# A change to a kernel

A Trainium2 kernel in raw Bass. Each change is traced through the code before it is run; then its result is given, and at the end why.

## The inputs

From the reference program:

~~~python
kernel_name = 'mk_seq_preln_d1_jaxref_r8_f338ad'
_drawn_inputs = setup_inputs
def setup_inputs(seed: int=0):
    np.random.seed(seed)
    _w = jnp.asarray
    def _L0_attn_setup():
        import jax, jax.numpy as jnp
        import numpy as np
        B, S, E, H, D = (4, 256, 128, 16, 64)
        def _large_negative_number(dtype):
            return jnp.asarray(-0.7 * jnp.finfo(dtype).max, dtype=dtype)
        key = jax.random.key(seed)
        k1, k2, k3 = jax.random.split(key, 3)
        x = jax.random.normal(k1, (B, S, E), dtype=jnp.float32)
        qkv_w = jax.random.normal(k2, (E, H, 3 * D), dtype=jnp.float32) * (1.0 / np.sqrt(E))
        qkv_b = jnp.zeros((H, 3 * D), dtype=jnp.float32)
        out_w = jax.random.normal(k3, (H, D, E), dtype=jnp.float32) * (1.0 / np.sqrt(H * D))
        out_b = jnp.zeros((E,), dtype=jnp.float32)
        return {'x': x, 'qkv_w': qkv_w, 'qkv_b': qkv_b, 'out_w': out_w, 'out_b': out_b}
    _L0_attn_in = _L0_attn_setup()
    def _L0_ffn_setup():
        import jax, jax.numpy as jnp
        import numpy as np
        TOP_K = 2
        def _ffn(x, gw, uw, dw):
            return jax.nn.silu(x @ gw.T) * (x @ uw.T) @ dw.T
        key = jax.random.key(seed)
        ks = jax.random.split(key, 8)
        w = lambda k, shape: jax.random.normal(k, shape, jnp.float32) * 0.02
        return dict(x=jax.random.normal(ks[0], (4, 256, 128), jnp.float32), gate_w=w(ks[1], (8, 128)), expert_gate=w(ks[2], (8, 352, 128)), expert_up=w(ks[3], (8, 352, 128)), expert_down=w(ks[4], (8, 128, 352)), shared_gate=w(ks[5], (352, 128)), shared_up=w(ks[6], (352, 128)), shared_down=w(ks[7], (128, 352)))
    _L0_ffn_in = _L0_ffn_setup()
    _d = {'L0_attn_x': _L0_attn_in['x'], 'L0_attn_qkv_w': _L0_attn_in['qkv_w'], 'L0_attn_qkv_b': _L0_attn_in['qkv_b'], 'L0_attn_out_w': _L0_attn_in['out_w'], 'L0_attn_out_b': _L0_attn_in['out_b'], 'L0_ffn_gate_w': _L0_ffn_in['gate_w'], 'L0_ffn_expert_gate': _L0_ffn_in['expert_gate'], 'L0_ffn_expert_up': _L0_ffn_in['expert_up'], 'L0_ffn_expert_down': _L0_ffn_in['expert_down'], 'L0_ffn_shared_gate': _L0_ffn_in['shared_gate'], 'L0_ffn_shared_up': _L0_ffn_in['shared_up'], 'L0_ffn_shared_down': _L0_ffn_in['shared_down']}
    _x0 = _d['L0_attn_x']
    _d['L0_attn_x'] = jax.random.normal(jax.random.fold_in(jax.random.key(seed), 1), (1, 2048, 128), dtype=_x0.dtype)
    del _x0
    return _d
def setup_inputs(seed=0):
    import zlib
    import numpy as np
    out = dict(_drawn_inputs(seed))
    spreads = {'L0_attn_qkv_b': (0.0, 0.1), 'L0_attn_out_b': (0.0, 0.1)}
    factors = {'L0_ffn_gate_w': 8.0,
     'L0_ffn_expert_gate': 8.0,
     'L0_ffn_expert_up': 8.0,
     'L0_ffn_expert_down': 8.0,
     'L0_ffn_shared_gate': 5.962,
     'L0_ffn_shared_up': 5.923,
     'L0_ffn_shared_down': 5.963}
    for name, (base, spread) in spreads.items():
        noise = np.random.default_rng([zlib.crc32(name.encode()), seed]).standard_normal(out[name].shape)
        drawn = base * np.exp(spread * noise) if base else spread * noise
        out[name] = jnp.asarray(drawn.astype(out[name].dtype))
    for name, factor in factors.items():
        out[name] = (out[name] * factor).astype(out[name].dtype)
    return out
~~~

## The kernel

This version passes the check below. Parts that the changes do not touch are left out, as marked.

~~~python
# ... lines 1 to 3 stand in the diff
F32, F32R = mybir.dt.float32, mybir.dt.float32r
F16, BF16, U32 = mybir.dt.float16, mybir.dt.bfloat16, mybir.dt.uint32
ALU, ACT = mybir.AluOpType, mybir.ActivationFunctionType
AX_X = mybir.AxisListType.X
P = 128
T = 2048
BLK = 512
NB = T // BLK
NT = T // P
H, D = 16, 64
# ... lines 14 to 16 left out
NG = len(GROUPS)
PRING, STRING, BGRING = 5, 2, 3
LAG = 3
EPS = 1e-5
NEG = -1.0e30
P_SCALE_LN = 2.772588722239781
F, FC = 352, 3
EXPERTS = 8
SHARED = EXPERTS
STEPS = NB * FC
# ... lines 27 to 33 stand in the diff
SPLIT_SLOT = 5
def ends_block(n):
    b, p = GROUPS[n]
    return p == 2 * b + 1
def max_width(t, c):
    return min(BLK, P * (t + 1) - BLK * c)
# ... lines 40 to 50 stand in the diff
        if n == MAX_TO:
            return False
        slots[n].append(task)
        used += vector_time(task)
    return True
def background(h):
    i, s = divmod(h, 2)
    slots = [[] for _ in range(NG)]
    if s == 0 and i:
        slots[ATT_LAST[0]].append(("att_t", i - 1, 3))
        slots[ATT_LAST[1]].append(("att_y", i - 1, 3))
    if s == 1:
        for b in range(NB - 1):
            slots[ATT_SLOTS[b][0]].append(("att_t", i, b))
            slots[ATT_SLOTS[b][1]].append(("att_y", i, b))
# ... lines 66 to 77 stand in the diff
                taken[n] += 0.6
# ... lines 79 to 92 stand in the diff
NUMBER = {t: k for k, t in enumerate(TASKS)}
BG_TOTAL = len(TASKS)
assert len(NUMBER) == BG_TOTAL
def wait(eng, sem, value):
    if not isinstance(value, int) or value > 0:
        eng.wait_ge(sem, value)
def layer_kernel(nc, x_tok, x_t, qkv_w, qk_bias_in, v_bias, out_w, out_bias, gate_w_t, ffn_w, out_t):
    ctx = ExitStack()
    with ctx:
        def sb(name, shape, dtype):
            return ctx.enter_context(nc.sbuf_tensor(name, shape, dtype))
        def psum(name, shape, dtype):
            return ctx.enter_context(nc.psum_tensor(name, shape, dtype))
        def sem(name):
            return ctx.enter_context(nc.semaphore(name))
        res = sb("res", [P, T], F32)
# ... lines 109 to 111 left out
        q_hihi = [sb(f"q_hihi{s}", [P, T], F32R) for s in range(2)]
        k_lohi = [sb(f"k_lohi{s}", [P, T], F32R) for s in range(2)]
        q_lo_shift = [sb(f"q_lo_shift{s}", [P, T], F32R) for s in range(2)]
        k_hi_one = [sb(f"k_hi_one{s}", [P, T], F32R) for s in range(2)]
        v_parts = [sb(f"v_parts{s}", [P, 2, NT, VW], F16) for s in range(2)]
        prob = sb("prob", [P, PRING, 2 * BLK], F32)
        p_hi = sb("p_hi", [P, PRING, 2 * BLK], F16)
        p_lo = sb("p_lo", [P, PRING, 2 * BLK], F16)
        row_max = sb("row_max", [P, NT, NB], F32)
        neg_max = sb("neg_max", [P, NT], F32)
# ... lines 122 to 129 stand in the diff
        att_lo = sb("att_lo", [P, BLK], F32R)
        w_raw = [sb(f"w_raw{s}", [P, 2, 3 * D], F32) for s in range(2)]
        w_hi = [sb(f"w_hi{s}", [P, 2, 2 * D], F32R) for s in range(2)]
        w_lo = [sb(f"w_lo{s}", [P, 2, 2 * D], F32R) for s in range(2)]
        qk_bias = [sb(f"qk_bias{s}", [P, 2], F32) for s in range(2)]
        vb = sb("vb", [P, PAIRS], F32)
        wo_all = sb("wo_all", [P, PAIRS, P], F32)
        wo_hi = [sb(f"wo_hi{s}", [P, P], F32R) for s in range(2)]
        wo_lo = [sb(f"wo_lo{s}", [P, P], F32R) for s in range(2)]
        obias = sb("obias", [P, 1], F32)
# ... lines 140 to 149 stand in the diff
        gate_w = sb("gate_w", [P, EXPERTS], F32)
        lg = sb("lg", [P, NT, EXPERTS], F32)
        lg_max = sb("lg_max", [P, NT, 1], F32)
        pr = sb("pr", [P, NT, EXPERTS], F32)
        pr_sum = sb("pr_sum", [P, NT, 1], F32)
# ... lines 155 to 157 left out
        top_w = sb("top_w", [P, NT, 2], F32)
        wsum = sb("wsum", [P, NT, 1], F32)
        iota8 = sb("iota8", [P, 1, EXPERTS], F32)
        hot = sb("hot", [P, 2, NT, EXPERTS], F32)
        comb = sb("comb", [P, NT, EXPERTS], F32)
# ... lines 163 to 172 stand in the diff
        w_tok = attn[:, :, :].rearrange("p a b -> p (a b)")
        comb_t = w_tok[0:EXPERTS, :]
        comb_dram = nc.dram_tensor("comb_dram", [EXPERTS, T], F32, kind="Internal").ap()
        st = psum("st", [P, STRING, 2, BLK], F32)
        bg = psum("bg", [P, BGRING, BLK], F32)
# ... lines 178 to 181 left out
        x_landed = [sem(f"x_landed{b}") for b in range(NB)]
        small_landed = sem("small_landed")
        w_landed = [sem(f"w_landed{s}") for s in range(2)]
        wo_landed, wo_hi_ready, wo_lo_ready = sem("wo_landed"), sem("wo_hi_ready"), sem("wo_lo_ready")
        w_hi_ready, w_lo_ready = sem("w_hi_ready"), sem("w_lo_ready")
        consts, pool_self, masks_ready = sem("consts"), sem("pool_self"), sem("masks_ready")
        one_rows = sem("one_rows")
        ones_ready, eps_ready = sem("ones_ready"), sem("eps_ready")
        bias_sum_ready, res_bias_ready = sem("bias_sum_ready"), sem("res_bias_ready")
# ... lines 191 to 196 stand in the diff
        res_ready = sem("res_ready")
        st_ready, exp_done = sem("st_ready"), sem("exp_done")
        p_lo_ready = sem("p_lo_ready")
        p_used, rden_ready, attn_ready = sem("p_used"), sem("rden_ready"), sem("attn_ready")
        bg_ready, bg_drained = sem("bg_ready"), sem("bg_drained")
        qk_hi_ready, k_hi_landed = sem("qk_hi_ready"), sem("k_hi_landed")
        q_hi_landed = [sem(f"q_hi_landed{b}") for b in range(NB)]
        k_lo_landed = [sem(f"k_lo_landed{b}") for b in range(NB)]
        v_hi_ready = sem("v_hi_ready")
        neg_max_ready, shift_landed = sem("neg_max_ready"), sem("shift_landed")
        att_hi_ready = sem("att_hi_ready")
        logits_ready, router_max, router, router_exp, comb_ready = sem("logits_ready"), sem("router_max"), sem("router"), sem("router_exp"), sem("comb_ready")
        comb_t_ready, comb_t_copied, comb_stored = sem("comb_t_ready"), sem("comb_t_copied"), sem("comb_stored")
        e_landed = [sem(f"e_landed{s}") for s in range(2)]
        w_tok_landed, xw_ready, xw_hi_ready, xw_lo_ready = sem("w_tok_landed"), sem("xw_ready"), sem("xw_hi_ready"), sem("xw_lo_ready")
        e_hi_ready, e_lo_ready = sem("e_hi_ready"), sem("e_lo_ready")
        gu_ready, silu_done, h_ready = sem("gu_ready"), sem("silu_done"), sem("h_ready")
        h_hi_ready, h_lo_ready, down_done = sem("h_hi_ready"), sem("h_lo_ready"), sem("down_done")
        out_copied_act, out_copied_dve, out_stored = sem("out_copied_act"), sem("out_copied_dve"), sem("out_stored")
        N_CONST = 5
# ... lines 217 to 219 left out
        def blk(b):
            return slice(b * BLK, (b + 1) * BLK)
        def tile(t):
            return slice(t * P, (t + 1) * P)
        def drained(task):
            return NUMBER[task] + 1
# ... lines 226 to 236 left out
        def _(sp):
            def pair_weights(i):
                s = i % 2
                sp.dma_start(w_raw[s][:], qkv_w[:, 2 * i:2 * i + 2, :]).then_inc(w_landed[s], 16)
                sp.dma_start(qk_bias[s][:], qk_bias_in[i, :, :]).then_inc(w_landed[s], 16)
            x_rows = x_tok.rearrange("(t p) d -> p t d", p=P)
            for b in range(NB):
                sp.dma_start(attn[:, 4 * b:4 * b + 4, :], x_rows[:, 4 * b:4 * b + 4, :]).then_inc(x_landed[b], 16)
                if b == 0:
                    pair_weights(0)
            sp.dma_start(wo_all[:], out_w.rearrange("(i p) e -> p i e", p=P)).then_inc(wo_landed, 16)
            sp.dma_start(vb[:], v_bias).then_inc(wo_landed, 16)
            sp.dma_start(obias[:], out_bias).then_inc(small_landed, 16)
            sp.dma_start(gate_w[:], gate_w_t).then_inc(small_landed, 16)
            sp.dma_start(res[:], x_t).then_inc(res_landed, 16)
            pair_weights(1)
            def spread_head(h):
                s = h % 2
                def copy_q_hi(b):
                    sp.wait_ge(qk_hi_ready, h * NB + b + 1)
                    for rows in (slice(0, D), slice(D, P)):
                        sp.dma_start(q_hihi[s][rows, blk(b)].bitcast(F32), k_lohi[s][0:D, blk(b)].bitcast(F32)
                                     ).then_inc(q_hi_landed[b], 16)
                def copy_k_lo(b):
                    sp.wait_ge(q_hi_landed[b], (h + 1) * 32)
                    sp.wait_ge(bg_drained, drained(("qk", h, b)))
                    sp.dma_start(k_lohi[s][0:D, blk(b)].bitcast(F32), q_lo_shift[s][D:P, blk(b)].bitcast(F32)
                                 ).then_inc(k_lo_landed[b], 16)
                copy_q_hi(0)
# ... lines 266 to 279 stand in the diff
                    sp.wait_ge(st_ready, h * NG + 1)
                    pair_weights(i + 1)
                if h + 1 < H:
                    spread_head(h + 1)
# ... lines 284 to 288 left out
            sp.wait_ge(comb_t_copied, 4)
            sp.dma_start(comb_dram, comb_t).then_inc(comb_stored, 16)
            sp.wait_ge(comb_stored, 16)
            def body(p, s, first, last):
                if last:
                    return
                if not first:
                    sp.wait_ge(xw_ready, p * NB)
# ... lines 297 to 300 left out
                sp.wait_ge(e_hi_ready, p + 1)
                sp.wait_ge(e_lo_ready, p + 1)
                expert_weights(p + 2, s, p + 1)
            passes(sp, body)
            for b in range(NB):
                done = (out_copied_act, out_copied_dve)[b % 2]
                sp.wait_ge(done, b // 2 + 1)
                sp.dma_start(out_t[:, blk(b)], xn[:, blk(b)]).then_inc(out_stored, 16)
            sp.wait_ge(out_stored, 16 * NB)
        @block.gpsimd
        def _(pool):
            nc.gpsimd.memset(ones_mean[:], 1.0 / P).then_inc(ones_ready, 1)
            nc.gpsimd.memset(ident[:], 0.0).then_inc(pool_self, 1)
            pool.wait_ge(pool_self, 1)
            nc.gpsimd.affine_select(out=ident[:], in_=ident[:], compare_op=ALU.not_equal, fill=1.0, base=0,
# ... lines 316 to 325 stand in the diff
            for s in range(2):
                nc.gpsimd.memset(v_parts[s][:, :, :, D:D + 1], 1.0).then_inc(consts, 1)
            nc.gpsimd.memset(row_max[:], -3.0e38).then_inc(consts, 1)
            nc.gpsimd.iota(iota8[:, 0, :], pattern=[[1, EXPERTS]], base=0, channel_multiplier=0,
                           allow_small_or_imprecise_dtypes=True).then_inc(consts, 1)
            def split_pair_weights(i):
                pool.wait_ge(w_hi_ready, i + 1)
                nc.gpsimd.tensor_tensor(w_lo[i % 2][:], w_raw[i % 2][:, :, 0:2 * D], w_hi[i % 2][:], ALU.subtract
                                        ).then_inc(w_lo_ready, 1)
            def split_out_weights(i):
                pool.wait_ge(wo_hi_ready, i + 1)
# ... lines 337 to 352 stand in the diff
                pool.wait_ge(exp_done, G + 1)
                ring = n % PRING
                a = prob[:, ring].rearrange("p (k c) -> p k c", k=2)[:, :, lo:hi]
                b = p_hi[:, ring].rearrange("p (k c) -> p k c", k=2)[:, :, lo:hi]
                o = p_lo[:, ring].rearrange("p (k c) -> p k c", k=2)[:, :, lo:hi]
                nc.gpsimd.tensor_tensor(o, a, b, ALU.subtract).then_inc(p_lo_ready, 1)
            for h in range(H):
# ... lines 360 to 365 stand in the diff
                        split_out_weights(i + 1)
            def expert_lo(p, s):
                pool.wait_ge(e_hi_ready, p + 1)
                nc.gpsimd.tensor_tensor(e_lo[s][:, 0:3 * FC * P], e_raw[s][:], e_hi[s][:, 0:3 * FC * P],
                                        ALU.subtract).then_inc(e_lo_ready, 1)
            def weighted_input(p, b):
                if b == 0:
                    pool.wait_ge(w_tok_landed, p * 16 + 16)
                wait(pool, xw_lo_ready, p * NB + b - 1)
# ... lines 375 to 394 left out
        def _(act):
# ... lines 396 to 399 left out
            def first_hi(b):
                act.wait_ge(ln_turned, b + 1)
                nc.scalar.copy(xn_hi[:, blk(b)], mean_bank[b]).then_inc(xn_hi_ready, 1)
            def first_copy(b):
                act.wait_ge(xn_lo_ready, b + 1)
                nc.scalar.copy(xn[:, blk(b)], mean_bank[b]).then_inc(xn_ready, 1)
# ... lines 406 to 412 stand in the diff
                nc.scalar.activation(std[:, 4 * b:4 * b + 4], y_bank[b][:, 0:4], ACT.Sqrt, bias=eps[:]
                                     ).then_inc(ln_std, 1)
            def second_norm():
                for b in range(NB):
                    act.wait_ge(ln_centered, b + 1)
                    nc.scalar.activation(sq[:, blk(b)], xn[:, blk(b)], ACT.Square).then_inc(ln_sq, 1)
# ... lines 419 to 421 left out
                for b in range(NB):
                    act.wait_ge(xn_ready, NB + b + 1)
                    nc.scalar.copy(xn_hi[:, blk(b)], xn[:, blk(b)]).then_inc(xn_hi_ready, 1)
            def split_pair_weights(i):
                act.wait_ge(w_landed[i % 2], (i // 2 + 1) * 32)
                nc.scalar.copy(w_hi[i % 2][:], w_raw[i % 2][:, :, 0:2 * D]).then_inc(w_hi_ready, 1)
            def split_out_weights(i):
                act.wait_ge(wo_landed, 32)
                nc.scalar.copy(wo_hi[i % 2][:], wo_all[:, i, :]).then_inc(wo_hi_ready, 1)
            def exps(h, n):
                G = h * NG + n
                lo, hi = columns(n)
                act.wait_ge(st_ready, G + 1)
                wait(act, p_used, G - PRING + 1)
                src = st[:, n % STRING, :, lo:hi]
                o32 = prob[:, n % PRING].rearrange("p (k c) -> p k c", k=2)[:, :, lo:hi]
                o16 = p_hi[:, n % PRING].rearrange("p (k c) -> p k c", k=2)[:, :, lo:hi]
                nc.scalar.activation(o32, src, ACT.Exp, bias=p_bias[:], scale=D ** -0.5)
                nc.scalar.activation(o16, src, ACT.Exp, bias=p_bias[:], scale=D ** -0.5).then_inc(exp_done, 1)
# ... lines 441 to 447 stand in the diff
            first_deviation(0)
            first_deviation(1)
# ... lines 450 to 459 left out
            first_qk_hi(2)
            first_copy(2)
# ... lines 462 to 468 stand in the diff
                    exps(h, n)
                    if n == SPLIT_SLOT and s == 0 and i + 1 < PAIRS:
                        split_pair_weights(i + 1)
                    if n == SPLIT_SLOT and s == 1 and i + 1 < PAIRS:
                        split_out_weights(i + 1)
            def expert_hi(p, s, landed):
                act.wait_ge(e_landed[s], landed)
                nc.scalar.copy(e_hi[s][:, 0:3 * FC * P], e_raw[s][:]).then_inc(e_hi_ready, 1)
# ... lines 477 to 480 left out
            for b in range(NB):
                act.wait_ge(comb_t_ready, 1)
                nc.scalar.copy(comb_t[:, blk(b)], mean_bank[b][0:EXPERTS, :]).then_inc(comb_t_copied, 1)
            def hidden_hi(Q, q):
                act.wait_ge(h_ready, Q + 1)
                wait(act, down_done, Q - HRING + 1)
                nc.scalar.copy(h_hi[q % HRING], h32[q % HRING]).then_inc(h_hi_ready, 1)
            def body(p, s, first, last):
                for q in range(STEPS):
# ... lines 490 to 496 left out
                    if q == 2:
                        wait(act, down_done, p * STEPS)
                        expert_hi(p + 1, 1 - s, e_count(p, s))
                    if 3 <= q < 3 + NB:
                        b = q - 3
                        act.wait_ge(xw_ready, p * NB + b + 1)
                        nc.scalar.copy(xw_hi[1 - s][:, blk(b)], xw32[:, b % 2]).then_inc(xw_hi_ready, 1)
# ... lines 504 to 507 left out
            for b in (0, 2):
                act.wait_ge(down_done, 8 * STEPS + FC * (b + 1))
                nc.scalar.copy(xn[:, blk(b)], y_bank[b]).then_inc(out_copied_act, 1)
        @block.vector
        def _(dve):
            def first_stats(b):
# ... lines 514 to 518 left out
                for t in range(4 * b, 4 * b + 4):
                    mv = nc.vector.bn_aggr(mean_var[:, t, :], stats[:, t, :])
                mv.then_inc(ln_mean_var, 1)
# ... lines 522 to 527 stand in the diff
                                        ).then_inc(xn_lo_ready, 1)
            def normal(b):
                dve.wait_ge(ln_spread, b + 1)
                nc.vector.tensor_tensor(xn[:, blk(b)], xn[:, blk(b)], mean_bank[b], ALU.mult).then_inc(xn_ready, 1)
# ... lines 532 to 537 left out
            def second_norm():
# ... lines 539 to 542 left out
                for b in range(NB):
                    dve.wait_ge(ln_std, b + 1)
                    nc.vector.reciprocal(rstd[:, 4 * b:4 * b + 4], std[:, 4 * b:4 * b + 4]).then_inc(ln_rstd, 1)
# ... lines 546 to 549 left out
            def background_task(task):
                k = NUMBER[task]
                bank = bg[:, k % BGRING]
                dve.wait_ge(bg_ready, k + 1)
                if task[0] == "qk":
                    h, b = task[1:]
                    s, i = h % 2, h // 2
# ... lines 557 to 568 stand in the diff
                    quad = bank.rearrange("p (t h c) -> p h t c", t=4, h=2)
                    nc.vector.tensor_copy(v_quad(i % 2, q, 0, D), quad).then_inc(v_hi_ready, 1)
                    dve.wait_ge(v_hi_ready, i * 4 + q + 1)
                    nc.vector.tensor_tensor(v_quad(i % 2, q, D + 1, VW), quad, v_quad(i % 2, q, 0, D), ALU.subtract
# ... lines 573 to 586 stand in the diff
                    nc.vector.tensor_copy(att_hi[:], bank).then_inc(att_hi_ready, 1)
                    dve.wait_ge(att_hi_ready, i * NB + b + 1)
# ... lines 589 to 594 stand in the diff
                B, s = h * NB + b, h % 2
                dve.wait_ge(p_used, h * NG + n + 1)
                nc.vector.reciprocal(rden[:, B % 2], pv4[:, :, D:D + 1]).then_inc(rden_ready, 1)
                dve.wait_ge(rden_ready, B + 1)
                nc.vector.tensor_tensor(attn[:, 4 * b:4 * b + 4, s * D:(s + 1) * D], pv4[:, :, 0:D],
                                        rden[:, B % 2].broadcast_to([P, 4, D]), ALU.mult).then_inc(attn_ready, 1)
            for s in range(2):
                nc.vector.memset(k_hi_one[s][D:D + 1, :].bitcast(F32), 1.0).then_inc(one_rows, 1)
# ... lines 603 to 628 stand in the diff
                    if ends_block(m) and (h or m < n):
                        normalise(h if m < n else h - 1, m)
                    for task in SLOTS[h][n]:
                        background_task(task)
# ... lines 633 to 643 left out
            nc.vector.tensor_reduce(lg_max[:, :, 0], logits, AX_X, ALU.max).then_inc(router_max, 1)
# ... lines 645 to 685 left out
        def _(pe):
# ... lines 687 to 690 left out
            def turn_rows(b):
                pe.wait_ge(ln_rows, b + 1)
                for t in range(4):
                    mm = nc.tensor.transpose(mean_bank[b][:, tile(t)], attn[:, 4 * b + t, :], ident[:])
                mm.then_inc(ln_turned, 1)
            def second_norm():
# ... lines 697 to 699 left out
                for b in range(NB):
                    pe.wait_ge(ln_sq, b + 1)
                    for t in range(4):
                        mm = nc.tensor.matmul(y_bank[b][:, t:t + 1], sq[:, tile(4 * b + t)], ones_mean[:, 0:1],
                                              start=True, stop=True)
                    mm.then_inc(ln_var, 1)
                for b in range(NB):
                    pe.wait_ge(ln_rstd, b + 1)
                    for t in range(4 * b, 4 * b + 4):
                        mm = nc.tensor.matmul(mean_bank[b][:, tile(t % 4)], rstd[:, t:t + 1].broadcast_to([P, P]),
                                              ident[:], start=True, stop=True)
                    mm.then_inc(ln_spread, 1)
            def background_task(task):
                k = NUMBER[task]
                bank = bg[:, k % BGRING]
                wait(pe, bg_drained, k - BGRING + 1)
                if task[0] == "qk":
# ... lines 717 to 720 left out
                    mm3(bank, w_hi[ws][:, s], w_lo[ws][:, s], xn_hi[:, blk(b)], xn_lo[:, blk(b)], True, True
                        ).then_inc(bg_ready, 1)
                elif task[0] == "v":
                    i, q = task[1:]
                    pe.wait_ge(w_landed[i % 2], (i // 2 + 1) * 32)
                    for r in range(4):
                        mm = nc.tensor.matmul(bank[:, tile(r)], xn[:, tile(4 * q + r)], w_raw[i % 2][:, :, 2 * D:3 * D],
                                              start=True, stop=True)
                    mm.then_inc(bg_ready, 1)
                elif task[0] == "max":
                    h, t, c = task[1:]
                    s = h % 2
# ... lines 733 to 752 stand in the diff
                    for r in range(4):
                        mm = nc.tensor.transpose(bank[:, tile(r)], attn[:, 4 * b + r, :], ident[:])
                    mm.then_inc(bg_ready, 1)
                elif task[0] == "att_y":
                    i, b = task[1:]
                    pe.wait_ge(wo_lo_ready, i + 1)
                    pe.wait_ge(bg_drained, drained(("att_t", i, b)))
                    mm3(bank, wo_hi[i % 2][:], wo_lo[i % 2][:], att_hi[:], att_lo[:], True, True).then_inc(bg_ready, 1)
            def scores(h, n, k):
                G, s = h * NG + n, h % 2
                b, p = GROUPS[n]
# ... lines 764 to 772 stand in the diff
                diagonal = kt >= 4 * b
                nc.tensor.matmul(out, k_lohi[s][:, tile(kt)], q_hihi[s][:, q], start=True, stop=False)
                mm = nc.tensor.matmul(out, k_hi_one[s][0:D + 1, tile(kt)], q_lo_shift[s][0:D + 1, q],
                                      start=False, stop=not diagonal)
                if diagonal:
                    j = kt - 4 * b
                    mm = nc.tensor.matmul(st[:, n % STRING, k, tile(j)], ident_r[:], mask_cols_r[:],
                                          start=False, stop=True)
                if k == 1:
                    mm.then_inc(st_ready, 1)
            def p_times_v(h, n, k):
                b, p = GROUPS[n]
                B, (i, s) = h * NB + b, divmod(h, 2)
                if k == 0:
                    if i == 0:
                        pe.wait_ge(bg_drained, drained(("v", 0, p // 2)))
                    elif n == 0 and s == 0:
                        pe.wait_ge(bg_drained, drained(("v", i, 3)))
                    if p == 0:
                        wait(pe, attn_ready, B)
                    pe.wait_ge(p_lo_ready, h * NG + n + 1)
                kt = 2 * p + k
                v = v_parts[i % 2][:, s, kt]
                for j in range(max(0, kt - 4 * b), 4):
                    out = pv4[:, j, :]
                    cols = slice(k * BLK + j * P, k * BLK + (j + 1) * P)
# ... lines 799 to 802 left out
                    mm = nc.tensor.matmul(out, p_lo[:, n % PRING, cols], v[:, 0:D + 1],
                                          start=False, stop=(kt == 4 * b + j), skip_group_check=True)
                if k == 1:
                    mm.then_inc(p_used, 1)
            pe.wait_ge(ones_ready, 2)
            for b in range(NB):
                turn_rows(b)
                if b > 1:
                    pe.wait_ge(xn_lo_ready, b - 1)
                    background_task(PROLOGUE[b - 2])
# ... lines 813 to 825 stand in the diff
            pe.wait_ge(res_bias_ready, 1)
            for h in range(H):
                for n in range(NG):
                    for task in SLOTS[h][n][0:1]:
                        background_task(task)
# ... lines 831 to 845 left out
            pe.wait_ge(bg_drained, BG_TOTAL)
            second_norm()
            pe.wait_ge(xn_ready, 2 * NB)
            for t in range(NT):
                mm = nc.tensor.matmul(st[:, 0, 0, t * EXPERTS:(t + 1) * EXPERTS], xn[:, tile(t)], gate_w[:],
# ... lines 851 to 853 left out
            for t in range(NT):
                mm = nc.tensor.transpose(mean_bank[t // 4][0:EXPERTS, tile(t % 4)], comb[:, t, :], ident[:])
# ... lines 856 to 889 left out
def kernel(L0_attn_x, L0_attn_qkv_w, L0_attn_qkv_b, L0_attn_out_w, L0_attn_out_b, L0_ffn_gate_w,
# ... lines 891 to 895 left out
    def rows(*parts):
# ... lines 897 to 907 left out
    bias = np.asarray(L0_attn_qkv_b)
# ... lines 909 to 921 left out
    args = [nc.dram_tensor(n, a.shape, mybir.dt.from_np(a.dtype), kind="ExternalInput").ap()
            for n, a in arrays.items()]
    args.append(nc.dram_tensor("out_t", (P, T), F32, kind="ExternalOutput").ap())
# ... lines 925 to 927 left out
~~~

## The check

Each version is built for the chip and then run in the instruction-level simulator with its race detector on. The run must end, and the outputs must be finite and agree with the reference within bounds. A version can fail by a data race, a semaphore race, a deadlock, NaN or inf, wrong values, a read of memory that it has not written, or a refusal by the build. The simulator fills memory that was never written with NaN and refuses most reads of bytes that still belong to an earlier tile. The race detector takes semaphore waits and drains, with what follows from them, as order. Queue order serves between TensorE's matmuls and transposes, except in the row-tile case below; on another engine it does not order a compute instruction's write after an earlier compute instruction's read, whatever the distance. It also counts as data races, when nothing orders them, two engines on one PSUM bank and 32-partition quadrant, reads included; two matmuls from different row tiles of one tiling mode into one bank and quadrant; and two Pool instructions in which different Q7 cores both read or both write the same 16 partitions, the cores being counted from each operand's start partition. A wait on an engine's compute instruction covers its earlier compute instructions. Most reads of SBUF or PSUM bytes last written under another tensor's name are refused, padding included.

## Change 1, to the kernel above

~~~diff
--- before.py
+++ after.py
@@ -1,3 +1,4 @@
+import itertools
 from contextlib import ExitStack
 import concourse.bass as bass
 from concourse import mybir
@@ -27,7 +28,10 @@
 HRING = 4
 FLAG = 3
 V_SLOTS = ((8, 13), (5, 12))
-V_FIRST = (0, 2, 4, 7)
+V_FIRST = (0, 3, 8, 12)
+QK_FIRST = (1, 2, 4, 6)
+MAX_FIRST = ((0, 3), (1, 3), (2, 3), (3, 3), (4, 2), (5, 4), (6, 3), (7, 4), (8, 3))
+SHIFT_FIRST = (4, 9)
 ATT_SLOTS = ((6, 8), (10, 12), (16, 18))
 ATT_LAST = (4, 6)
 MAX_FROM, MAX_TO, SHIFT_SLOT = 4, 18, 18
@@ -40,11 +44,11 @@
 def vector_time(task):
     if task[0] == "max":
         return 0.17 + max_width(task[2], task[3]) / 960.0
-    return {"qk": 1.4, "v": 1.4, "att_t": 1.4, "att_y": 0.7, "shift": 0.5}[task[0]]
-def max_tasks(h):
-    return [("max", h, t, c) for t in range(NT) for c in range((t + 4) // 4)]
-def fill(slots, tasks, room):
-    n, used = MAX_FROM, 0.0
+    return {"qk": 1.4, "v": 1.4, "att_t": 1.4, "att_y": 0.7, "shift": 0.5, "first_shift": 0.5}[task[0]]
+def max_tasks(h, blocks=range(NB)):
+    return [("max", h, t, c) for b in blocks for t in range(4 * b, 4 * b + 4) for c in range(b + 1)]
+def fill(slots, tasks, room, n):
+    used = 0.0
     for task in tasks:
         while n < MAX_TO and used + 0.5 * vector_time(task) > room[n]:
             n, used = n + 1, 0.0
@@ -66,12 +70,18 @@
     if h == 0:
         for q in range(4):
             slots[V_FIRST[q]].append(("v", 0, q))
+        tasks = iter(max_tasks(0, (2, 3)))
+        for n, count in MAX_FIRST:
+            slots[n].extend(itertools.islice(tasks, count))
     if i + 1 < PAIRS:
         for k in range(2):
             slots[V_SLOTS[s][k]].append(("v", i + 1, 2 * s + k))
     if h + 1 < H:
         for b in range(NB):
-            slots[b].append(("qk", h + 1, b))
+            slots[b if h else QK_FIRST[b]].insert(0, ("qk", h + 1, b))
+        if h == 0:
+            for b in (2, 3):
+                slots[SHIFT_FIRST[b - 2]].insert(0, ("first_shift", b))
         taken = [sum(map(vector_time, slot)) for slot in slots]
         for n in range(NG):
             if ends_block((n - LAG - 1) % NG):
@@ -79,14 +89,15 @@
         level = 1.5
         while True:
             trial = [list(slot) for slot in slots]
-            if fill(trial, max_tasks(h + 1), [max(level - x, 0.1) for x in taken]):
+            if fill(trial, max_tasks(h + 1), [max(level - x, 0.1) for x in taken],
+                    MAX_FROM if h else SHIFT_FIRST[1]):
                 break
             level += 0.02
         slots = trial
         slots[SHIFT_SLOT].insert(0, ("shift", h + 1))
     return slots
 PROLOGUE = [("qk", 0, b) for b in range(NB)]
-PROLOGUE += max_tasks(0) + [("shift", 0)]
+PROLOGUE += max_tasks(0, (0,)) + [("first_shift", 0)] + max_tasks(0, (1,)) + [("first_shift", 1)]
 TAIL = [("att_t", PAIRS - 1, 3), ("att_y", PAIRS - 1, 3)]
 SLOTS = [background(h) for h in range(H)]
 TASKS = PROLOGUE + [t for slots in SLOTS for slot in slots for t in slot] + TAIL
@@ -122,8 +133,6 @@
         shift_row = sb("shift_row", [NT, P], F32R)
         std = sb("std", [P, NT], F32)
         rstd = sb("rstd", [P, NT], F32)
-        stats = sb("stats", [P, NT, 6], F32)
-        mean_var = sb("mean_var", [P, NT, 2], F32)
         attn = sb("attn", [P, NT, 2 * D], F32)
         rden = sb("rden", [P, 2, 4, 1], F32)
         att_hi = sb("att_hi", [P, BLK], F32R)
@@ -140,10 +149,9 @@
         res_bias = sb("res_bias", [P, 1], F32)
         ones_mean = sb("ones_mean", [P, P], F32)
         ident = sb("ident", [P, P], F32)
-        mask_rows = sb("mask_rows", [P, P], F32)
+        mask_wide = sb("mask_wide", [P, BLK], F32)
         mask_cols = sb("mask_cols", [P, P], F32)
         ident_r = sb("ident_r", [P, P], F32R)
-        mask_rows_r = sb("mask_rows_r", [P, P], F32R)
         mask_cols_r = sb("mask_cols_r", [P, P], F32R)
         eps = sb("eps", [P, 1], F32)
         p_bias = sb("p_bias", [P, 1], F32)
@@ -163,10 +171,13 @@
         xw32 = sb("xw32", [P, 2, BLK], F32)
         e_raw = [sb(f"e_raw{s}", [P, 3 * FC * P], F32) for s in range(2)]
         h_lo = sb("h_lo", [P, HRING, BLK], F32R)
+        stats = e_raw[1][:, 0:6 * NT].rearrange("p (t c) -> p t c", c=6)
+        mean_var = e_raw[1][:, 6 * NT:8 * NT].rearrange("p (t c) -> p t c", c=2)
         sq = prob[:, 0:2, :].rearrange("p a b -> p (a b)")
         pflat = prob[:, :, :].rearrange("p a b -> p (a b)")
         silu = [pflat[:, k * BLK:(k + 1) * BLK] for k in range(HRING)]
         h32 = [pflat[:, (HRING + k) * BLK:(HRING + k + 1) * BLK] for k in range(HRING)]
+        masked = [xw32[:, 0], xw32[:, 1], e_raw[0][:, 0:BLK]]
         e_hi, e_lo = k_hi_one, q_lo_shift
         h_hi = [t[:, 3 * FC * P:3 * FC * P + BLK] for t in e_hi + e_lo]
         xw_hi, xw_lo = q_hihi, k_lohi
@@ -191,6 +202,10 @@
         ln_stats, ln_mean_var, ln_rows, ln_turned = sem("ln_stats"), sem("ln_mean_var"), sem("ln_rows"), sem("ln_turned")
         first_std, first_rstd = sem("first_std"), sem("first_rstd")
         res_landed = sem("res_landed")
+        first_k_landed = [sem(f"first_k_landed{b}") for b in range(NB)]
+        first_one_landed = [sem(f"first_one_landed{b}") for b in range(NB)]
+        first_max_ready = sem("first_max_ready")
+        first_shift_landed = [sem(f"first_shift_landed{b}") for b in range(NB)]
         ln_mean, ln_centered, ln_sq, ln_var = sem("ln_mean"), sem("ln_centered"), sem("ln_sq"), sem("ln_var")
         ln_std, ln_rstd, ln_spread, xn_ready = sem("ln_std"), sem("ln_rstd"), sem("ln_spread"), sem("xn_ready")
         xn_hi_ready, xn_lo_ready = sem("xn_hi_ready"), sem("xn_lo_ready")
@@ -266,14 +281,41 @@
                 for b in range(1, NB):
                     copy_q_hi(b)
                     copy_k_lo(b - 1)
+                    if h == 1 and b == 1:
+                        first_shift(2)
                 sp.dma_start(k_hi_one[s][0:D, :].bitcast(F32), k_lohi[s][D:P, :].bitcast(F32)).then_inc(k_hi_landed, 16)
                 copy_k_lo(NB - 1)
+                if h == 1:
+                    first_shift(3)
                 for b in range(NB):
                     sp.wait_ge(k_lo_landed[b], (h + 1) * 16)
                 sp.wait_ge(bg_drained, drained(("shift", h)))
                 sp.dma_start(q_lo_shift[s][D:D + 1, :].bitcast(F32),
                              shift_row[:, :].bitcast(F32)).then_inc(shift_landed, 16)
-            spread_head(0)
+            def first_spread(b):
+                sp.wait_ge(qk_hi_ready, b + 1)
+                for rows in (slice(0, D), slice(D, P)):
+                    sp.dma_start(q_hihi[0][rows, blk(b)].bitcast(F32), k_lohi[1][0:D, blk(b)].bitcast(F32)
+                                 ).then_inc(q_hi_landed[b], 16)
+                sp.dma_start(k_lohi[0][D:P, blk(b)].bitcast(F32), k_lohi[1][D:P, blk(b)].bitcast(F32)
+                             ).then_inc(first_k_landed[b], 16)
+                sp.wait_ge(bg_drained, drained(("qk", 0, b)))
+                sp.dma_start(k_lohi[0][0:D, blk(b)].bitcast(F32), q_lo_shift[0][D:P, blk(b)].bitcast(F32)
+                             ).then_inc(k_lo_landed[b], 16)
+                sp.dma_start(k_hi_one[0][0:D, blk(b)].bitcast(F32), k_lohi[1][D:P, blk(b)].bitcast(F32)
+                             ).then_inc(first_one_landed[b], 16)
+            def first_shift(b):
+                sp.wait_ge(k_lo_landed[b], 16)
+                sp.wait_ge(bg_drained, drained(("first_shift", b)))
+                sp.dma_start(q_lo_shift[0][D:D + 1, blk(b)].bitcast(F32),
+                             h_lo[0:4, b, 0:P].bitcast(F32)).then_inc(first_shift_landed[b], 16)
+            for b in range(NB):
+                first_spread(b)
+            first_shift(0)
+            first_shift(1)
+            for b in range(NB):
+                sp.wait_ge(first_k_landed[b], 16)
+                sp.wait_ge(first_one_landed[b], 16)
             for h in range(H):
                 i, s = divmod(h, 2)
                 if s == 0 and 0 < i < PAIRS - 1:
@@ -316,10 +358,11 @@
                                     pattern=[[-1, P]], channel_multiplier=1).then_inc(ones_ready, 1)
             nc.gpsimd.memset(eps[:], EPS).then_inc(eps_ready, 1)
             nc.gpsimd.memset(p_bias[:], P_SCALE_LN).then_inc(consts, 1)
-            nc.gpsimd.memset(mask_rows[:], 0.0).then_inc(pool_self, 1)
+            nc.gpsimd.memset(mask_wide[:], 0.0).then_inc(pool_self, 1)
             nc.gpsimd.memset(mask_cols[:], 0.0).then_inc(pool_self, 1)
             pool.wait_ge(pool_self, 3)
-            nc.gpsimd.affine_select(out=mask_rows[:], in_=mask_rows[:], compare_op=ALU.is_ge, fill=NEG, base=0,
+            nc.gpsimd.affine_select(out=mask_wide[:, BLK - P:BLK], in_=mask_wide[:, BLK - P:BLK],
+                                    compare_op=ALU.is_ge, fill=NEG, base=0,
                                     pattern=[[-1, P]], channel_multiplier=1).then_inc(masks_ready, 1)
             nc.gpsimd.affine_select(out=mask_cols[:], in_=mask_cols[:], compare_op=ALU.is_ge, fill=NEG, base=0,
                                     pattern=[[1, P]], channel_multiplier=-1).then_inc(masks_ready, 1)
@@ -337,16 +380,7 @@
                 nc.gpsimd.tensor_tensor(wo_lo[i % 2][:], wo_all[:, i, :], wo_hi[i % 2][:], ALU.subtract
                                         ).then_inc(wo_lo_ready, 1)
             split_pair_weights(0)
-            for b in range(NB):
-                pool.wait_ge(first_rstd, b + 1)
-                for t in range(4 * b, 4 * b + 4):
-                    row = nc.gpsimd.tensor_scalar(attn[:, t, :], attn[:, t, :], mean_var[:, t, 0:1], rstd[:, t:t + 1],
-                                                  ALU.subtract, ALU.mult)
-                row.then_inc(ln_rows, 1)
             split_out_weights(0)
-            pool.wait_ge(res_bias_ready, 1)
-            pool.wait_ge(res_landed, 16)
-            nc.gpsimd.tensor_scalar(res[:], res[:], res_bias[:, 0:1], None, ALU.add).then_inc(res_ready, 1)
             def p_low(h, n):
                 G = h * NG + n
                 lo, hi = columns(n)
@@ -360,6 +394,10 @@
                 i, s = divmod(h, 2)
                 for n in range(NG):
                     p_low(h, n)
+                    if h == 0 and n == SPLIT_SLOT:
+                        pool.wait_ge(res_bias_ready, 1)
+                        pool.wait_ge(res_landed, 16)
+                        nc.gpsimd.tensor_scalar(res[:], res[:], res_bias[:, 0:1], None, ALU.add).then_inc(res_ready, 1)
                     if n == SPLIT_SLOT and s == 0 and i + 1 < PAIRS:
                         split_pair_weights(i + 1)
                     if n == SPLIT_SLOT and s == 1 and i + 1 < PAIRS:
@@ -406,7 +444,7 @@
             def first_qk_hi(b):
                 k = NUMBER[("qk", 0, b)]
                 act.wait_ge(bg_ready, k + 1)
-                nc.scalar.activation(k_lohi[0][:, blk(b)], bg[:, k % BGRING], ACT.Identity, bias=qk_bias[0][:, 0:1]
+                nc.scalar.activation(k_lohi[1][:, blk(b)], bg[:, k % BGRING], ACT.Identity, bias=qk_bias[0][:, 0:1]
                                      ).then_inc(qk_hi_ready, 1)
             def deviation(b):
                 act.wait_ge(ln_var, b + 1)
@@ -441,7 +479,6 @@
             act.wait_ge(ones_ready, 2)
             nc.scalar.copy(ident_r[:], ident[:]).then_inc(consts, 1)
             act.wait_ge(masks_ready, 2)
-            nc.scalar.copy(mask_rows_r[:], mask_rows[:]).then_inc(consts, 1)
             nc.scalar.copy(mask_cols_r[:], mask_cols[:]).then_inc(consts, 1)
             split_pair_weights(0)
             act.wait_ge(eps_ready, 1)
@@ -462,7 +499,7 @@
             first_qk_hi(3)
             first_copy(3)
             split_out_weights(0)
-            act.wait_ge(consts, N_CONST + 3)
+            act.wait_ge(consts, N_CONST + 2)
             for h in range(H):
                 i, s = divmod(h, 2)
                 for n in range(NG):
@@ -522,6 +559,12 @@
             def first_reciprocal(b):
                 dve.wait_ge(first_std, b + 1)
                 nc.vector.reciprocal(rstd[:, 4 * b:4 * b + 4], std[:, 4 * b:4 * b + 4]).then_inc(first_rstd, 1)
+            def first_rows(b):
+                dve.wait_ge(first_rstd, b + 1)
+                for t in range(4 * b, 4 * b + 4):
+                    row = nc.vector.tensor_scalar(attn[:, t, :], attn[:, t, :], mean_var[:, t, 0:1], rstd[:, t:t + 1],
+                                                  ALU.subtract, ALU.mult)
+                row.then_inc(ln_rows, 1)
             def first_low(b):
                 dve.wait_ge(xn_hi_ready, b + 1)
                 nc.vector.tensor_tensor(xn_lo[:, blk(b)], mean_bank[b], xn_hi[:, blk(b)], ALU.subtract
@@ -557,12 +600,16 @@
                     bias = qk_bias[i % 2][:, s:s + 1]
                     if b == 0:
                         dve.wait_ge(w_landed[i % 2], (i // 2 + 1) * 32)
+                    hi = k_lohi[s] if h else k_lohi[1]
+                    if h == 1:
+                        dve.wait_ge(q_hi_landed[b], 32)
+                        dve.wait_ge(first_k_landed[b], 16)
+                        dve.wait_ge(first_one_landed[b], 16)
                     if h:
-                        nc.vector.tensor_scalar(k_lohi[s][:, blk(b)], bank, bias, None, ALU.add
-                                                ).then_inc(qk_hi_ready, 1)
+                        nc.vector.tensor_scalar(hi[:, blk(b)], bank, bias, None, ALU.add).then_inc(qk_hi_ready, 1)
                     dve.wait_ge(qk_hi_ready, h * NB + b + 1)
                     nc.vector.scalar_tensor_tensor(out=q_lo_shift[s][:, blk(b)], in0=bank, scalar=bias,
-                                                   in1=k_lohi[s][:, blk(b)].bitcast(F32), op0=ALU.add,
+                                                   in1=hi[:, blk(b)].bitcast(F32), op0=ALU.add,
                                                    op1=ALU.subtract).then_inc(bg_drained, 1)
                 elif task[0] == "v":
                     i, q = task[1:]
@@ -573,14 +620,27 @@
                                             ).then_inc(bg_drained, 1)
                 elif task[0] == "max":
                     h, t, c = task[1:]
-                    nc.vector.tensor_reduce(row_max[:, t, c:c + 1], bank[:, 0:max_width(t, c)], AX_X,
-                                            ALU.max).then_inc(bg_drained, 1)
-                    if (t, c) == (NT - 1, NB - 1):
+                    width = max_width(t, c)
+                    if c == t // 4:
+                        nc.vector.tensor_tensor_reduce(
+                            masked[k % BGRING][:, 0:width], bank[:, 0:width], mask_wide[:, BLK - width:BLK], 1.0,
+                            -3.0e38, ALU.add, ALU.max, row_max[:, t, c:c + 1]).then_inc(bg_drained, 1)
+                    else:
+                        nc.vector.tensor_reduce(row_max[:, t, c:c + 1], bank, AX_X, ALU.max).then_inc(bg_drained, 1)
+                    b = t // 4
+                    if h == 0 and (t, c) == (4 * b + 3, b):
+                        dve.wait_ge(bg_drained, k + 1)
+                        nc.vector.tensor_reduce(neg_max[:, 4 * b:4 * b + 4], row_max[:, 4 * b:4 * b + 4, :], AX_X,
+                                                ALU.max, negate=True).then_inc(first_max_ready, 1)
+                    elif (t, c) == (NT - 1, NB - 1):
                         dve.wait_ge(bg_drained, k + 1)
                         nc.vector.tensor_reduce(neg_max[:], row_max[:], AX_X, ALU.max, negate=True
                                                 ).then_inc(neg_max_ready, 1)
+                elif task[0] == "first_shift":
+                    b = task[1]
+                    nc.vector.tensor_copy(h_lo[0:4, b, 0:P], bank[0:4, 0:P]).then_inc(bg_drained, 1)
                 elif task[0] == "shift":
-                    wait(dve, shift_landed, task[1] * 16)
+                    wait(dve, shift_landed, (task[1] - 1) * 16)
                     nc.vector.tensor_copy(shift_row[:], bank[0:NT, 0:P]).then_inc(bg_drained, 1)
                 elif task[0] == "att_t":
                     i, b = task[1:]
@@ -589,6 +649,8 @@
                     nc.vector.tensor_tensor(att_lo[:], bank, att_hi[:], ALU.subtract).then_inc(bg_drained, 1)
                 elif task[0] == "att_y":
                     b = task[2]
+                    if task[1:] == (0, 0):
+                        dve.wait_ge(res_ready, 1)
                     nc.vector.tensor_tensor(res[:, blk(b)], res[:, blk(b)], bank, ALU.add).then_inc(bg_drained, 1)
             def normalise(h, n):
                 b = GROUPS[n][0]
@@ -603,26 +665,30 @@
             first_stats(0)
             first_stats(1)
             first_reciprocal(0)
+            first_rows(0)
             first_stats(2)
             first_reciprocal(1)
+            first_rows(1)
+            first_low(0)
             first_stats(3)
             first_reciprocal(2)
-            first_low(0)
-            first_reciprocal(3)
+            first_rows(2)
             first_low(1)
             background_task(PROLOGUE[0])
+            first_reciprocal(3)
+            first_rows(3)
             first_low(2)
             background_task(PROLOGUE[1])
             first_low(3)
             background_task(PROLOGUE[2])
             background_task(PROLOGUE[3])
+            dve.wait_ge(consts, N_CONST)
+            dve.wait_ge(masks_ready, 2)
+            for task in PROLOGUE[4:]:
+                background_task(task)
             dve.wait_ge(small_landed, 32)
             dve.wait_ge(bias_sum_ready, 1)
             nc.vector.tensor_tensor(res_bias[:], pv[:, 256:257], obias[:], ALU.add).then_inc(res_bias_ready, 1)
-            dve.wait_ge(consts, N_CONST)
-            for task in PROLOGUE[4:]:
-                background_task(task)
-            dve.wait_ge(res_ready, 1)
             for h in range(H):
                 for n in range(NG):
                     m = (n - LAG - 1) % NG
@@ -733,20 +799,19 @@
                     if t % 4 == 0 and c == 0:
                         pe.wait_ge(q_hi_landed[t // 4], (h + 1) * 32)
                         pe.wait_ge(k_lo_landed[t // 4], (h + 1) * 16)
+                        if h == 0:
+                            pe.wait_ge(first_k_landed[t // 4], 16)
                     width = max_width(t, c)
-                    wide = max(256, width)
-                    diagonal = c == t // 4
-                    if diagonal and wide > width:
-                        pe.wait_ge(k_lo_landed[t // 4], (h + 1) * 16)
-                    mm = nc.tensor.matmul(bank[:, 0:wide], q_hihi[s][:, tile(t)],
-                                          k_lohi[s][:, c * BLK:c * BLK + wide], start=True, stop=not diagonal)
-                    if diagonal:
-                        mm = nc.tensor.matmul(bank[:, width - P:width], ident_r[:], mask_rows_r[:],
-                                              start=False, stop=True)
+                    mm = nc.tensor.matmul(bank[:, 0:width], q_hihi[s][:, tile(t)],
+                                          k_lohi[s][:, c * BLK:c * BLK + width], start=True, stop=True)
                     mm.then_inc(bg_ready, 1)
                 elif task[0] == "shift":
-                    pe.wait_ge(neg_max_ready, task[1] + 1)
+                    pe.wait_ge(neg_max_ready, task[1])
                     nc.tensor.transpose(bank[0:NT, 0:P], neg_max[:], ident[:]).then_inc(bg_ready, 1)
+                elif task[0] == "first_shift":
+                    b = task[1]
+                    pe.wait_ge(first_max_ready, b + 1)
+                    nc.tensor.transpose(bank[0:4, 0:P], neg_max[:, 4 * b:4 * b + 4], ident[:]).then_inc(bg_ready, 1)
                 elif task[0] == "att_t":
                     i, b = task[1:]
                     pe.wait_ge(attn_ready, (i * 2 + 1) * NB + b + 1)
@@ -764,9 +829,12 @@
                 lo, hi = columns(n)
                 if k == 0:
                     wait(pe, exp_done, G - STRING + 1)
-                if k == 0 and n == 0:
-                    pe.wait_ge(shift_landed, (h + 1) * 16)
-                    pe.wait_ge(k_hi_landed, (h + 1) * 16)
+                if k == 0 and p == 0 and h == 0:
+                    pe.wait_ge(first_shift_landed[b], 16)
+                    pe.wait_ge(first_one_landed[b], 16)
+                elif k == 0 and n == 0:
+                    pe.wait_ge(shift_landed, h * 16)
+                    pe.wait_ge(k_hi_landed, h * 16)
                 kt = 2 * p + k
                 out = st[:, n % STRING, k, lo:hi]
                 q = slice(b * BLK + lo, b * BLK + hi)
@@ -813,13 +881,15 @@
             for b in (2, 3):
                 pe.wait_ge(xn_lo_ready, b + 1)
                 background_task(PROLOGUE[b])
+            pe.wait_ge(consts, N_CONST + 2)
+            for task in PROLOGUE[4:9]:
+                background_task(task)
             pe.wait_ge(wo_landed, 32)
             for i in range(PAIRS):
                 mm = nc.tensor.matmul(pv[:, 256:257], wo_all[:, i, :], vb[:, i:i + 1],
                                       start=(i == 0), stop=(i == PAIRS - 1))
             mm.then_inc(bias_sum_ready, 1)
-            pe.wait_ge(consts, N_CONST + 3)
-            for task in PROLOGUE[4:]:
+            for task in PROLOGUE[9:]:
                 background_task(task)
             pe.wait_ge(xn_ready, NB)
             pe.wait_ge(one_rows, 2)
~~~

### Trace

1. Hunks in diff order.
 - import itertools.
 - `V_FIRST`, `QK_FIRST`, `MAX_FIRST`, `SHIFT_FIRST`: the task schedule of head 0.
 - `fill`, `max_tasks`, `background`, `PROLOGUE`: task order and numbers, hence bg banks.
 - SBUF: `stats`/`mean_var` move into `e_raw[1]`, `masked` aliases `xw32` and `e_raw[0]`, `mask_wide` replaces `mask_rows`/`mask_rows_r`.
 - New semaphores: `first_k_landed`, `first_one_landed`, `first_max_ready`, `first_shift_landed`.
 - SP: `first_spread` and `first_shift`, two of the latter inside `spread_head(1)`.
 - Pool: mask memset, row normalisation removed, `res` add moved to head 0, slot 5.
 - ACT: head 0 hi goes to `k_lohi[1]`, one const copy fewer.
 - DVE: `first_rows`, qk waits, `tensor_tensor_reduce`, `first_shift`, `att_y` wait, new prologue order.
 - PE: unmasked max matmuls, per-block shift, changed waits.

2. Task counts. Blocks 2 and 3 hold 4·3 + 4·4 = 28 max tasks; `MAX_FIRST` sums 3+3+3+3+2+4+3+4+3 = 28. Block 2's twelfth falls in slot 3, its shift heads slot 4. Block 3 ends in slot 8, its shift heads slot 9. `PROLOGUE` is qk 0..3, max 4..7, shift 8, max 9..16, shift 17; PE's `[4:9]` and `[9:]` split it without loss.

3. `consts`. Pool gives 5 (p_bias, two v_parts, row_max, iota8), ACT now 2. `N_CONST + 2` = 7 is right. Can DVE's `consts >= 5` be met by ACT's pair plus three? The Pool memsets precede `split_pair_weights(0)`. The qk matmul uses the `w_lo` made there, and DVE has taken all four qk tasks by then. The `w_lo` wait itself is in left-out lines, but DVE's place after the four qk tasks is kept.

4. Masks. The zero memset is waited with `pool_self, 3`. The select keeps p - j >= 0 in the last 128 columns. For t=5, c=1: width 256, `mask_wide[:, 256:512]` puts the triangle at bank columns 128..255, which is tile 5. For t=15, c=3 the width is 512. The bank holds exactly `0:width`, all freshly written. Operands: one PSUM input, one SBUF input, SBUF output, all starting at partition 0; this agrees with the one-PSUM-input rule of the Trainium skill's PSUM page. The sum is finite and the max starts at -3.0e38.

5. Is `masked` rewritten unordered? Index k%3 is written again by task k+3 at the earliest. That task waits for `bg_ready` of a matmul which PE issued after `bg_drained >= k+1`. Closed. `e_raw[0]` gets expert data only after SP has passed `drained(("shift", 15))`, beyond the last max, provided the left-out loads stand after the head loop. `stats` lies in `e_raw[1]`, disjoint from it.

6. First normalisation on DVE. `bn_aggr` increments `ln_mean_var`, ACT's std follows, `first_std` leads to the reciprocal, and `first_rstd` to the rows. That chain covers the bn_stats reads of `attn` before the in-place write and the read of `mean_var`. The Vector page warns that DRAIN does not make same-engine read-after-write safe; here semaphores do it.

7. Does the new DVE order deadlock? `first_low(0)` now precedes `first_stats(3)`, and `PROLOGUE[0]` precedes `first_rows(3)`. PE: turn 0, 1, 2, then qk 0 after `xn_lo_ready` 1, then turn 3. PE therefore needs no rows 3 for qk 0. ACT must run `first_hi(0)` before `first_deviation(3)`, and `first_qk_hi(0)` before `first_hi(3)`. Those calls are in left-out lines. The old DVE order, with `first_low(0)` ahead of `first_reciprocal(3)` and task 0 ahead of `first_low(3)`, is consistent with such an order but does not prove it. This remains a residual risk.

8. Head 0 spreading. ACT writes q_hi/k_hi to `k_lohi[1]`; DMAs fill both halves of `q_hihi[0]`, `k_lohi[0][D:P]` and `k_hi_one[0][0:D]`; k_lo comes from `q_lo_shift[0][D:P]` after `drained(("qk",0,b))`. PE's max waits for q, k_lo and first_k. Scores wait for first_one and first_shift at p=0 of each block: n=0, 2, 6, 12. Every read byte has a landed writer.

9. Is `k_lohi[1]` overwritten too early by head 1? DVE's qk(1,b) waits `q_hi_landed[b]` 32, `first_k_landed` 16, `first_one_landed` 16. The fourth DMA reads `q_lo_shift[0]`, not this buffer. Head 1 can raise `q_hi_landed[b]` only after that very DVE instruction, so 32 is unambiguous. PE waits for block 3 at slot 4, ahead of qk(1,3) at slot 6.

10. `first_shift(3)` waits `k_lo_landed[3] >= 16` after head 1's copy on that semaphore was issued. Can head 1's counts fill it? PE took 16 at slot 4, qk(1,3) followed, and SP waited for its drain before that copy. The first 16 are already in. The shift row overwrites row 64 only after k_lo was read.

11. SP progress: `spread_head(1)` needs qk(1,0) slot 1, qk(1,1) slot 2, shift(2) slot 4, qk(1,2) slot 4, qk(1,3) slot 6, shift(3) slot 9. Scores at n=6 need only slot 4 work and at n=12 slot 9 work. Head 1 max tasks begin in slot 9 behind `first_shift(3)`. No cycle.

12. `row_max` write after read: the last head 0 reduce increments `first_max_ready`, PE's shift(3) waits 4, DVE then waits that task's `bg_ready`, and only afterwards come the head 1 maxes. `neg_max` is covered likewise. Later heads count one lower: `neg_max_ready >= h`, `shift_landed` and `k_hi_landed` at h·16, with the DVE wait `(h-1)·16`. For h=1 these are 1, 16, 16 and none. Right.

13. V tasks: v1 in slot 3 serves n=4, v2 in slot 8 serves n=10, v3 in slot 12 serves n=18. `res_bias` reads pv before `res_bias_ready` frees PE. Pool's `res` add waits on prologue work only, and att_y(0,0) waits `res_ready`.

14. Space. Change: +2048 -512 -512 -384 -128 = +512 bytes. Printed tensors:
 - eight [P,T] 65536, v_parts 16512 (VW=129), prob/p_hi/p_lo 40960, `res` plus three like it 32768;
 - row_max to att_lo 13280, weights 13312;
 - constants 4608 (ones, ident, cols, two rounded, wide);
 - xw32, e_raw, h_lo 21504, small ones 3008.
 Sum 211488 against about 212,800, leaving about 1,300 for the left-out router tensors and padding. Two of 512 and one of 128 would fit. Narrow, and not decidable in full.

15. Weighing. No printed access is unordered. Residual risks are ACT's left-out order (step 7), space (step 14) and the argument order of `tensor_tensor_reduce`. The riskiest new access is DVE's head 1 write to `k_lohi[1]`, closed by `dve.wait_ge(first_one_landed[b], 16)` and its two companions. The forecast is a pass.

Verdict before the run: it passes the check (chance of passing: 79 in 100).

### Result

The version deadlocked.

~~~text
DeadlockException: Deadlock detected!
simulate(): machine quiescent with 35 timeline(s) still parked — deadlock:
  core 0 I-137: parked on SemWait { wait: SyncWait { sync_type: semaphore, id: 158, ant_name: Some("bg_drained"), wait_mode: sem_ge_imm, wait_value: Some(56), wait_reg: None }, receive_overhead_ns: 0 }
  core 0 I-1567: parked on SemWait { wait: SyncWait { sync_type: semaphore, id: 151, ant_name: Some("st_ready"), wait_mode: sem_ge_imm, wait_value: Some(11), wait_reg: None }, receive_overhead_ns: 4 }
  core 0 I-3560: parked on SemWait { wait: SyncWait { sync_type: semaphore, id: 169, ant_name: Some("v_hi_ready"), wait_mode: sem_ge_imm, wait_value: Some(5), wait_reg: None }, receive_overhead_ns: 7 }
[cut]
~~~

## Trying a fix

The message's `v_hi_ready` wait for 5 is DVE's own wait in the v task, `i * 4 + q + 1` with i = 1, q = 0. Change 1 moved `("v", 0, 3)` to slot 12 of head 0 through `V_FIRST`, while `V_SLOTS` puts `("v", 1, 0)` in slot 8. By then the copies of `("v", 0, 0)`, `("v", 0, 1)`, `("v", 0, 2)` and `("v", 1, 0)` have given 4, and the fifth lies behind the wait. `("v", 1, 0)` has number 54; `("first_shift", 3)` is 55, so SP's wait for 56 on `bg_drained` is a consequence, as is ACT's for `st_ready`. A repair can restore the order of v tasks that the count assumes. Slot 8 serves: `background` appends the `V_FIRST` tasks before the `V_SLOTS` ones. The other printed counts by task index keep their order.

~~~diff
--- before.py
+++ after.py
@@ -29,5 +29,5 @@
 FLAG = 3
 V_SLOTS = ((8, 13), (5, 12))
-V_FIRST = (0, 3, 8, 12)
+V_FIRST = (0, 3, 8, 8)
 QK_FIRST = (1, 2, 4, 6)
 MAX_FIRST = ((0, 3), (1, 3), (2, 3), (3, 3), (4, 2), (5, 4), (6, 3), (7, 4), (8, 3))
~~~

Slot 8 now holds `("v", 0, 2)`, `("v", 0, 3)`, three max tasks and `("v", 1, 0)`, so the counts 3, 4 and 5 come in the order waited for. All engines take their numbers from `TASKS`, and `("first_shift", 3)` moves to 56 consistently. No buffer or count is added. The remaining risk is a fault that the stop in slot 8 hid, such as a race around `first_shift(3)` or head 1; the printed waits there look closed. Chance of passing: 85 in 100.

The patched version passed the check.

The run confirms that order was the fault, and nothing that the stop hid failed the check; the patched version was not run on a chip. The patch cures it for this schedule. It gives up the late place of `("v", 0, 3)`, which the change had put in slot 12, so slot 8 holds six tasks. The threshold `i * 4 + q + 1` still depends on task order and is the other place to mend.

## Why change 1 failed

A threshold computed from a task's own indices, on a semaphore that the tasks themselves raise one after another, holds only while the tasks run in index order; `dve.wait_ge(v_hi_ready, i * 4 + q + 1)` is such a threshold. The former `V_FIRST = (0, 2, 4, 7)` protected it, because pair 0 ended before slot 8. A chip would hang too (not run): the Trainium skill's page on debugging hangs names unsatisfiable semaphore waits as a cause.

The trace in hindsight. Step 13 went wrong. It placed "v2 in slot 8" and "v3 in slot 12" and tested them only against the `p_times_v` reads, as if the DVE body of the v task were indifferent to order. The printed `V_SLOTS`, the diff's `V_FIRST` and the v task in the kernel's listing, with the copy's `.then_inc(v_hi_ready, 1)` and the wait after it, were enough to count the copies.

Step 11's "No cycle" is false as well. It followed `first_shift(3)` to slot 9 without asking whether DVE gets through slot 8. Step 15 inherits both. Its "No printed access is unordered" also passed over the subtraction of `("v", 0, 3)`: its own threshold of 4 is already met by the copy of `("v", 1, 0)`, so that wait no longer counts its own copy. The run stopped before that read.

The counts of step 2 hold. The residual risks in steps 7 and 14, ACT's order and space, were not the failure; the build completed and head 0 was under way. The patched version keeps those lines unchanged.

To carry over. When a change reorders tasks in a static schedule, look for every semaphore threshold computed from a task's own indices, and count the increments in the new order. Do this above all where two families of tasks that share a semaphore now interleave.
